# PSUM re-partition: transposes and pair maps share one ring of three two-bank buffers, the z accumulator becomes a single bank, and the tail banks are reassigned

A Trainium2 kernel in raw Bass, reviewed for correctness before it was run.

## The reference

~~~python
import numpy as np
import jax
import jax.numpy as jnp
def _softmax(x, axis=-1):
    return jax.nn.softmax(x, axis=axis)
def _gelu(x):
    return jax.nn.gelu(x, approximate=True)
def _silu(x):
    return jax.nn.silu(x)
def _sigmoid(x):
    return jax.nn.sigmoid(x)
def _layernorm(x, axis=-1, eps=1e-05):
    m = jnp.mean(x, axis=axis, keepdims=True)
    v = jnp.var(x, axis=axis, keepdims=True)
    return (x - m) / jnp.sqrt(v + eps)
def _scatter_add(tgt, idx, src, axis=0):
    return tgt.at[idx].add(src)
def _segment_sum(src, seg, n):
    return jax.ops.segment_sum(src, seg, n)
kernel_name = 'mk_dlrm_tower_d1_rec_r8_0eab2f'
def setup_inputs(seed: int=0):
    np.random.seed(seed)
    _w = jnp.asarray
    def _rec_inputs():
        import jax
        import jax.numpy as jnp
        _tk = jax.random.key(seed)
        dense_ctx = jax.random.normal(jax.random.fold_in(_tk, 190), (512, 16), jnp.float32)
        ids = jnp.stack([jax.random.randint(jax.random.fold_in(_tk, 200 + f), (512,), 0, v, jnp.int32) for f, v in enumerate([1250, 1250, 125000, 12500, 12500, 125000, 12500, 12500, 12500, 1000, 1250, 1000, 1000, 1250, 1000, 12500, 125000, 12500, 12500, 1250, 12500, 125000, 1250, 1000, 12500, 125000, 1250, 1000, 1000, 1250, 1250, 125000, 12500, 1000, 1000, 1000, 1250, 1250, 12500, 1250])], axis=1)
        tbl_0 = 0.05 * jax.random.normal(jax.random.fold_in(_tk, 500 + 0), (1250, 32), jnp.float32)
        tbl_1 = 0.05 * jax.random.normal(jax.random.fold_in(_tk, 500 + 1), (1250, 32), jnp.float32)
        tbl_2 = 0.05 * jax.random.normal(jax.random.fold_in(_tk, 500 + 2), (125000, 32), jnp.float32)
        tbl_3 = 0.05 * jax.random.normal(jax.random.fold_in(_tk, 500 + 3), (12500, 32), jnp.float32)
        tbl_4 = 0.05 * jax.random.normal(jax.random.fold_in(_tk, 500 + 4), (12500, 32), jnp.float32)
        tbl_5 = 0.05 * jax.random.normal(jax.random.fold_in(_tk, 500 + 5), (125000, 32), jnp.float32)
        tbl_6 = 0.05 * jax.random.normal(jax.random.fold_in(_tk, 500 + 6), (12500, 32), jnp.float32)
        tbl_7 = 0.05 * jax.random.normal(jax.random.fold_in(_tk, 500 + 7), (12500, 32), jnp.float32)
        tbl_8 = 0.05 * jax.random.normal(jax.random.fold_in(_tk, 500 + 8), (12500, 32), jnp.float32)
        tbl_9 = 0.05 * jax.random.normal(jax.random.fold_in(_tk, 500 + 9), (1000, 32), jnp.float32)
        tbl_10 = 0.05 * jax.random.normal(jax.random.fold_in(_tk, 500 + 10), (1250, 32), jnp.float32)
        tbl_11 = 0.05 * jax.random.normal(jax.random.fold_in(_tk, 500 + 11), (1000, 32), jnp.float32)
        tbl_12 = 0.05 * jax.random.normal(jax.random.fold_in(_tk, 500 + 12), (1000, 32), jnp.float32)
        tbl_13 = 0.05 * jax.random.normal(jax.random.fold_in(_tk, 500 + 13), (1250, 32), jnp.float32)
        tbl_14 = 0.05 * jax.random.normal(jax.random.fold_in(_tk, 500 + 14), (1000, 32), jnp.float32)
        tbl_15 = 0.05 * jax.random.normal(jax.random.fold_in(_tk, 500 + 15), (12500, 32), jnp.float32)
        tbl_16 = 0.05 * jax.random.normal(jax.random.fold_in(_tk, 500 + 16), (125000, 32), jnp.float32)
        tbl_17 = 0.05 * jax.random.normal(jax.random.fold_in(_tk, 500 + 17), (12500, 32), jnp.float32)
        tbl_18 = 0.05 * jax.random.normal(jax.random.fold_in(_tk, 500 + 18), (12500, 32), jnp.float32)
        tbl_19 = 0.05 * jax.random.normal(jax.random.fold_in(_tk, 500 + 19), (1250, 32), jnp.float32)
        tbl_20 = 0.05 * jax.random.normal(jax.random.fold_in(_tk, 500 + 20), (12500, 32), jnp.float32)
        tbl_21 = 0.05 * jax.random.normal(jax.random.fold_in(_tk, 500 + 21), (125000, 32), jnp.float32)
        tbl_22 = 0.05 * jax.random.normal(jax.random.fold_in(_tk, 500 + 22), (1250, 32), jnp.float32)
        tbl_23 = 0.05 * jax.random.normal(jax.random.fold_in(_tk, 500 + 23), (1000, 32), jnp.float32)
        tbl_24 = 0.05 * jax.random.normal(jax.random.fold_in(_tk, 500 + 24), (12500, 32), jnp.float32)
        tbl_25 = 0.05 * jax.random.normal(jax.random.fold_in(_tk, 500 + 25), (125000, 32), jnp.float32)
        tbl_26 = 0.05 * jax.random.normal(jax.random.fold_in(_tk, 500 + 26), (1250, 32), jnp.float32)
        tbl_27 = 0.05 * jax.random.normal(jax.random.fold_in(_tk, 500 + 27), (1000, 32), jnp.float32)
        tbl_28 = 0.05 * jax.random.normal(jax.random.fold_in(_tk, 500 + 28), (1000, 32), jnp.float32)
        tbl_29 = 0.05 * jax.random.normal(jax.random.fold_in(_tk, 500 + 29), (1250, 32), jnp.float32)
        tbl_30 = 0.05 * jax.random.normal(jax.random.fold_in(_tk, 500 + 30), (1250, 32), jnp.float32)
        tbl_31 = 0.05 * jax.random.normal(jax.random.fold_in(_tk, 500 + 31), (125000, 32), jnp.float32)
        tbl_32 = 0.05 * jax.random.normal(jax.random.fold_in(_tk, 500 + 32), (12500, 32), jnp.float32)
        tbl_33 = 0.05 * jax.random.normal(jax.random.fold_in(_tk, 500 + 33), (1000, 32), jnp.float32)
        tbl_34 = 0.05 * jax.random.normal(jax.random.fold_in(_tk, 500 + 34), (1000, 32), jnp.float32)
        tbl_35 = 0.05 * jax.random.normal(jax.random.fold_in(_tk, 500 + 35), (1000, 32), jnp.float32)
        tbl_36 = 0.05 * jax.random.normal(jax.random.fold_in(_tk, 500 + 36), (1250, 32), jnp.float32)
        tbl_37 = 0.05 * jax.random.normal(jax.random.fold_in(_tk, 500 + 37), (1250, 32), jnp.float32)
        tbl_38 = 0.05 * jax.random.normal(jax.random.fold_in(_tk, 500 + 38), (12500, 32), jnp.float32)
        tbl_39 = 0.05 * jax.random.normal(jax.random.fold_in(_tk, 500 + 39), (1250, 32), jnp.float32)
        _rk = jax.random.fold_in(_tk, 7)
        W_top1 = 0.0354441 * jax.random.normal(jax.random.fold_in(_tk, 801), (796, 512), jnp.float32)
        W_top2 = 0.0441942 * jax.random.normal(jax.random.fold_in(_tk, 802), (512, 256), jnp.float32)
        W_top3 = 0.0625 * jax.random.normal(jax.random.fold_in(_tk, 803), (256, 1), jnp.float32)
        b_top1 = jnp.zeros((512,), jnp.float32)
        b_top2 = jnp.zeros((256,), jnp.float32)
        return (dense_ctx, ids, tbl_0, tbl_1, tbl_2, tbl_3, tbl_4, tbl_5, tbl_6, tbl_7, tbl_8, tbl_9, tbl_10, tbl_11, tbl_12, tbl_13, tbl_14, tbl_15, tbl_16, tbl_17, tbl_18, tbl_19, tbl_20, tbl_21, tbl_22, tbl_23, tbl_24, tbl_25, tbl_26, tbl_27, tbl_28, tbl_29, tbl_30, tbl_31, tbl_32, tbl_33, tbl_34, tbl_35, tbl_36, tbl_37, tbl_38, tbl_39, W_top1, b_top1, W_top2, b_top2, W_top3)
    dense_ctx, ids, tbl_0, tbl_1, tbl_2, tbl_3, tbl_4, tbl_5, tbl_6, tbl_7, tbl_8, tbl_9, tbl_10, tbl_11, tbl_12, tbl_13, tbl_14, tbl_15, tbl_16, tbl_17, tbl_18, tbl_19, tbl_20, tbl_21, tbl_22, tbl_23, tbl_24, tbl_25, tbl_26, tbl_27, tbl_28, tbl_29, tbl_30, tbl_31, tbl_32, tbl_33, tbl_34, tbl_35, tbl_36, tbl_37, tbl_38, tbl_39, W_top1, b_top1, W_top2, b_top2, W_top3 = _rec_inputs()
    def _L0_rec_setup():
        import jax, jax.numpy as jnp
        import numpy as np
        NUM_FIELDS = 40
        _I_IDX, _J_IDX = np.triu_indices(NUM_FIELDS, k=1)
        key = jax.random.key(seed)
        k1, k2 = jax.random.split(key)
        batch, num_fields, embed_dim = (1024, NUM_FIELDS, 32)
        num_interactions = num_fields * (num_fields - 1) // 2
        embeddings = jax.random.normal(k1, (batch, num_fields, embed_dim), dtype=jnp.float32)
        W = jax.random.normal(k2, (num_interactions, embed_dim, embed_dim), dtype=jnp.float32)
        return {'embeddings': embeddings, 'W': W}
    _L0_rec_all = _L0_rec_setup()
    _L0_rec_in = {k: v for k, v in _L0_rec_all.items() if k in ('W',)}
    del _L0_rec_all
    return {'dense_ctx': dense_ctx, 'ids': ids, 'tbl_0': tbl_0, 'tbl_1': tbl_1, 'tbl_2': tbl_2, 'tbl_3': tbl_3, 'tbl_4': tbl_4, 'tbl_5': tbl_5, 'tbl_6': tbl_6, 'tbl_7': tbl_7, 'tbl_8': tbl_8, 'tbl_9': tbl_9, 'tbl_10': tbl_10, 'tbl_11': tbl_11, 'tbl_12': tbl_12, 'tbl_13': tbl_13, 'tbl_14': tbl_14, 'tbl_15': tbl_15, 'tbl_16': tbl_16, 'tbl_17': tbl_17, 'tbl_18': tbl_18, 'tbl_19': tbl_19, 'tbl_20': tbl_20, 'tbl_21': tbl_21, 'tbl_22': tbl_22, 'tbl_23': tbl_23, 'tbl_24': tbl_24, 'tbl_25': tbl_25, 'tbl_26': tbl_26, 'tbl_27': tbl_27, 'tbl_28': tbl_28, 'tbl_29': tbl_29, 'tbl_30': tbl_30, 'tbl_31': tbl_31, 'tbl_32': tbl_32, 'tbl_33': tbl_33, 'tbl_34': tbl_34, 'tbl_35': tbl_35, 'tbl_36': tbl_36, 'tbl_37': tbl_37, 'tbl_38': tbl_38, 'tbl_39': tbl_39, 'W_top1': W_top1, 'b_top1': b_top1, 'W_top2': W_top2, 'b_top2': b_top2, 'W_top3': W_top3, 'L0_rec_W': _L0_rec_in['W']}
def reference(dense_ctx, ids, tbl_0, tbl_1, tbl_2, tbl_3, tbl_4, tbl_5, tbl_6, tbl_7, tbl_8, tbl_9, tbl_10, tbl_11, tbl_12, tbl_13, tbl_14, tbl_15, tbl_16, tbl_17, tbl_18, tbl_19, tbl_20, tbl_21, tbl_22, tbl_23, tbl_24, tbl_25, tbl_26, tbl_27, tbl_28, tbl_29, tbl_30, tbl_31, tbl_32, tbl_33, tbl_34, tbl_35, tbl_36, tbl_37, tbl_38, tbl_39, W_top1, b_top1, W_top2, b_top2, W_top3, L0_rec_W):
    import jax
    import jax.numpy as jnp
    def _L0_rec_ref(embeddings, W):
        import jax, jax.numpy as jnp
        import numpy as np
        NUM_FIELDS = 40
        _I_IDX, _J_IDX = np.triu_indices(NUM_FIELDS, k=1)
        vi = embeddings[:, _I_IDX, :]
        vj = embeddings[:, _J_IDX, :]
        return jnp.einsum('bke,kef,bkf->bk', vi, W, vj)
    e = jnp.stack([tbl_0[ids[:, 0]], tbl_1[ids[:, 1]], tbl_2[ids[:, 2]], tbl_3[ids[:, 3]], tbl_4[ids[:, 4]], tbl_5[ids[:, 5]], tbl_6[ids[:, 6]], tbl_7[ids[:, 7]], tbl_8[ids[:, 8]], tbl_9[ids[:, 9]], tbl_10[ids[:, 10]], tbl_11[ids[:, 11]], tbl_12[ids[:, 12]], tbl_13[ids[:, 13]], tbl_14[ids[:, 14]], tbl_15[ids[:, 15]], tbl_16[ids[:, 16]], tbl_17[ids[:, 17]], tbl_18[ids[:, 18]], tbl_19[ids[:, 19]], tbl_20[ids[:, 20]], tbl_21[ids[:, 21]], tbl_22[ids[:, 22]], tbl_23[ids[:, 23]], tbl_24[ids[:, 24]], tbl_25[ids[:, 25]], tbl_26[ids[:, 26]], tbl_27[ids[:, 27]], tbl_28[ids[:, 28]], tbl_29[ids[:, 29]], tbl_30[ids[:, 30]], tbl_31[ids[:, 31]], tbl_32[ids[:, 32]], tbl_33[ids[:, 33]], tbl_34[ids[:, 34]], tbl_35[ids[:, 35]], tbl_36[ids[:, 36]], tbl_37[ids[:, 37]], tbl_38[ids[:, 38]], tbl_39[ids[:, 39]]], axis=1)
    z = _L0_rec_ref(e, L0_rec_W)
    z = z.reshape(z.shape[0], -1)
    h = jnp.concatenate([z, dense_ctx], axis=1)
    h = jnp.maximum(h @ W_top1 + b_top1, 0.0)
    h = jnp.maximum(h @ W_top2 + b_top2, 0.0)
    y = h @ W_top3
    return y
_drawn_inputs = setup_inputs
def setup_inputs(seed=0):
    import zlib
    import numpy as np
    out = dict(_drawn_inputs(seed))
    spreads = {'b_top1': (0.0, 0.1), 'b_top2': (0.0, 0.1)}
    factors = {}
    for name, (base, spread) in spreads.items():
        noise = np.random.default_rng([zlib.crc32(name.encode()), seed]).standard_normal(out[name].shape)
        drawn = base * np.exp(spread * noise) if base else spread * noise
        out[name] = jnp.asarray(drawn.astype(out[name].dtype))
    for name, factor in factors.items():
        out[name] = (out[name] * factor).astype(out[name].dtype)
    return out
~~~

## The kernel before

This version passed the check below.

~~~python
from contextlib import ExitStack
import concourse.bass as bass
import numpy as np
from concourse import mybir
F32 = mybir.dt.float32
F32R = mybir.dt.float32r
I32 = mybir.dt.int32
ALU = mybir.AluOpType
ACT = mybir.ActivationFunctionType
P = 128
BATCH = 512
CHUNKS = BATCH // P
FIELDS = 40
DIM = 32
SLOTS = P // DIM
QUADS = FIELDS // SLOTS
CTX = 16
HID1, HID2 = 512, 256
M1, M2 = HID1 // P, HID2 // P
ORDER = list(range(FIELDS))
RING_U = 2
RING_P = 4
RING_ROWS = 12
RING_SPLIT = 3
RING_STREAM = 6
SPLIT_AT = (-1, 0, 4, 8, 12)
EARLY_FROM = 16
LIN_EVERY = (1, 1)
RING_W = 3
WCHUNKS = 5
def plan():
    ops_of = []
    for n in range(FIELDS):
        q, r = divmod(n, SLOTS)
        full = [(Q, [(n, tuple(range(SLOTS)))]) for Q in range(q)]
        ops = [full[i:i + 2] for i in range(0, len(full), 2)]
        if r == SLOTS - 1:
            a = SLOTS * q
            ops.append([(q, [(a + 3, (0, 1, 2))]), (q, [(a + 1, (0,)), (a + 2, (1,)), (a, (2,))])])
        ops_of.append(ops)
    return ops_of
OPS_OF = plan()
OPS = [op for ops in OPS_OF for op in ops]
TILES = [tile for op in OPS for tile in op]
FIRST_TILE = [sum(len(op) for op in OPS[:o]) for o in range(len(OPS))]
BLOCKS = [(t, stream, slots) for t, (quad, blocks) in enumerate(TILES) for stream, slots in blocks]
WBLOCKS = len(BLOCKS) // WCHUNKS
WPART = WBLOCKS // SLOTS
assert WBLOCKS * WCHUNKS == len(BLOCKS) and WPART * SLOTS == WBLOCKS
GROUP = DIM // SLOTS
ZTILE = SLOTS * GROUP
ZTILES = -(-len(TILES) // ZTILE)
CTX_ROW = 2 * SLOTS
assert (len(TILES) - ZTILE * (ZTILES - 1)) == CTX_ROW and CTX_ROW + CTX <= DIM
def z_place(t):
    return t // ZTILE, t % SLOTS, t % ZTILE // SLOTS
def pair_index(i, j):
    return i * FIELDS - i * (i + 1) // 2 + j - i - 1
def build(nc, ctx_rows, ids, tables, w_pairs, eye, selectors, w1, b1, w2, b2, w3, out):
    with ExitStack() as ctx:
        def sb(name, shape, dt=F32):
            return ctx.enter_context(nc.sbuf_tensor(name, shape, dt))
        def ps(name, shape):
            return ctx.enter_context(nc.psum_tensor(name, shape, F32))
        def sem(name):
            return ctx.enter_context(nc.semaphore(name))
        idx = sb("idx", [P, CHUNKS, FIELDS], I32)
        rows = sb("rows", [P, CHUNKS, RING_ROWS, DIM])
        split = sb("split", [P, RING_SPLIT, CHUNKS, 4, DIM], F32R)
        emb = sb("emb", [P, QUADS, BATCH])
        stream = sb("stream", [P, RING_STREAM, BATCH], F32R)
        wdense = sb("wdense", [P, 2, WPART * P])
        whi = sb("whi", [P, 2, WPART * P])
        wstack = sb("wstack", [P, RING_W, WBLOCKS * P], F32R)
        prod = sb("prod", [P, RING_P, 2 * BATCH])
        zt = sb("zt", [P, ZTILES, BATCH])
        w1_sb = sb("w1_sb", [P, ZTILES, HID1])
        w2_sb = sb("w2_sb", [P, M1, HID2])
        w3_sb = sb("w3_sb", [P, M2])
        b1_sb = sb("b1_sb", [P, M1])
        b2_sb = sb("b2_sb", [P, M2])
        ctx_sb = sb("ctx_sb", [DIM, BATCH])
        eye_sb = sb("eye_sb", [P, P])
        eye_r = sb("eye_r", [P, P], F32R)
        sel = sb("sel", [P, GROUP, DIM])
        h1 = sb("h1", [P, M1, BATCH])
        h2 = sb("h2", [P, M2, BATCH])
        y_sb = sb("y_sb", [1, BATCH])
        u_ps = [ps(f"u_ps{i}", [P, 2 * BATCH]) for i in range(RING_U)]
        z_ps = [ps(f"z_ps{i}", [P, BATCH]) for i in range(2)]
        turn_ps = ps("turn_ps", [P, BATCH])
        lin_ps = ps("lin_ps", [P, BATCH])
        ids_loaded = sem("ids_loaded")
        const_loaded = sem("const_loaded")
        mlp_loaded = sem("mlp_loaded")
        wload = [sem(f"wload{i}") for i in range(WCHUNKS)]
        wstacked = [sem(f"wstacked{i}") for i in range(WCHUNKS)]
        gathered = [sem(f"gathered{n}") for n in range(FIELDS)]
        eye_ready = sem("eye_ready")
        whi_done = sem("whi_done")
        wlo_done = sem("wlo_done")
        hi_done = sem("hi_done")
        lo_done = sem("lo_done")
        turned = sem("turned")
        landed = sem("landed")
        mapped = sem("mapped")
        weighted = sem("weighted")
        summed = sem("summed")
        ctx_placed = sem("ctx_placed")
        z_saved = sem("z_saved")
        lin_done = sem("lin_done")
        lin_saved = sem("lin_saved")
        last_added = sem("last_added")
        h1_ready = sem("h1_ready")
        h2_done = sem("h2_done")
        h2_ready = sem("h2_ready")
        y_done = sem("y_done")
        y_saved = sem("y_saved")
        stored = sem("stored")
        turn_of, turns = {}, 0
        for n in range(FIELDS):
            turn_of["field", n] = turns
            turns += 1
            if n % SLOTS == SLOTS - 1:
                turn_of["quad", n // SLOTS] = turns
                turns += 1
        op_index, o = [], 0
        for ops in OPS_OF:
            op_index.append(list(range(o, o + len(ops))))
            o += len(ops)
        NOPS = o
        LAST = NOPS - 1
        def op_of_tile(t):
            return max(o for o in range(NOPS) if FIRST_TILE[o] <= t)
        def last_op_of_chunk(c):
            return op_of_tile(BLOCKS[WBLOCKS * (c + 1) - 1][0])
        PARTS = [(0, 1, 2), (3, 4)]
        TAIL = (5, 6)
        turn_before = [max(op_index[n - 1][0], op_index[n - 1][-1] - 1) if n and op_index[n - 1] else
                       op_index[n][0] if op_index[n] else 0 for n in range(FIELDS)]
        for n in range(1, FIELDS):
            turn_before[n] = max(turn_before[n], turn_before[n - 1])
        turn_steps = [(turn_before[n] - 0.5, n, "turn", n) for n in range(FIELDS)]
        land_steps = [(turn_before[n] - 0.5, n, "land", n) for n in range(FIELDS)]
        for q in range(QUADS):
            n = SLOTS * q + SLOTS - 1
            at = max(turn_before[n] - 0.5, op_index[n][-1] - 3.5)
            turn_steps.append((at, n + 0.5, "turn_quad", q))
            land_steps.append((at, n + 0.5, "land_quad", q))
        hi_steps, lo_steps = [], []
        for n in range(FIELDS):
            behind = turn_before[max(n - 1, 0)] - 0.5
            early = n >= EARLY_FROM
            hi_steps.append((max(turn_before[n] - 5.5, behind), n - 1.5 if early else n - 0.5, "split", n))
            lo_steps.append((max(turn_before[n] - 3.5, behind), n - 0.5, "split", n))
        op_steps = [(o, 0, "op", o) for o in range(NOPS)]
        weight_steps = [(turn_before[max(n, 0)] - 0.5, n - 0.25, "weights", c) for c, n in enumerate(SPLIT_AT)]
        lin_steps, lin_save_steps = [], []
        for part, ks in enumerate(PARTS):
            at = op_of_tile(ZTILE * (ks[-1] + 1) - 1) + 5
            for m in range(M1):
                for k in ks:
                    lin_steps.append((at + 0.2, 0, "layer1", (part, m, k)))
                    at += LIN_EVERY[part]
                lin_save_steps.append((at - LIN_EVERY[part] + 1.2, 0, "save1", (part, m)))
                at += 1
        sums_after = {o: [s for s in (o - 3, o - 2) if s >= 0] for o in range(1, NOPS, 2)}
        left_sums = [o for o in range(NOPS) if not any(o in x for x in sums_after.values())]
        z_steps = [(o + 0.3, 0, "save_z", t // ZTILE) for o, sums in sums_after.items() for s in sums
                   for t in range(FIRST_TILE[s], FIRST_TILE[s] + len(OPS[s])) if (t + 1) % ZTILE == 0]
        def last_op_of_quad(q):
            return op_index[SLOTS * q + SLOTS - 1][-1]
        free = u_ps[(LAST - 1) % 2]
        tail_ps = [lin_ps[:], turn_ps[:], free[:, :BATCH], free[:, BATCH:]]
        block = ctx.enter_context(nc.Block())
        @block.sync
        def _(sp):
            sp.dma_start(idx[:], ids.rearrange("(c p) f -> p c f", p=P)).then_inc(ids_loaded, 16)
            def load_weights(c):
                if c >= 2:
                    sp.wait_ge(wstacked[c - 2], 16 * SLOTS * SLOTS)
                sp.dma_start(wdense[:, c % 2, :], w_pairs[c]).then_inc(wload[c], 16)
            def stack_weights(c):
                sp.wait_ge(whi_done, c + 1)
                sp.wait_ge(wlo_done, c + 1)
                if c >= RING_W:
                    sp.wait_ge(mapped, last_op_of_chunk(c - RING_W) + 1)
                n = WPART * P
                for k, part in enumerate((whi, wdense, whi, wdense)):
                    for q in range(SLOTS):
                        sp.dma_start(wstack[DIM * k:DIM * (k + 1), c % RING_W, q * n:(q + 1) * n].bitcast(F32),
                                     part[DIM * q:DIM * (q + 1), c % 2, :]).then_inc(wstacked[c], 16)
            load_weights(0)
            sp.dma_start(eye_sb[:], eye).then_inc(const_loaded, 16)
            sp.dma_start(sel[:], selectors).then_inc(const_loaded, 16)
            sp.dma_start(ctx_sb[:], ctx_rows).then_inc(const_loaded, 16)
            load_weights(1)
            for c in range(WCHUNKS):
                if c == RING_W:
                    sp.dma_start(w1_sb[:], w1.rearrange("k p n -> p k n")).then_inc(mlp_loaded, 16)
                    sp.dma_start(w2_sb[:], w2.rearrange("(k p) n -> p k n", p=P)).then_inc(mlp_loaded, 16)
                    sp.dma_start(w3_sb[:], w3).then_inc(mlp_loaded, 16)
                    sp.dma_start(b1_sb[:], b1).then_inc(mlp_loaded, 16)
                    sp.dma_start(b2_sb[:], b2).then_inc(mlp_loaded, 16)
                stack_weights(c)
                if c + 2 < WCHUNKS:
                    load_weights(c + 2)
            sp.wait_ge(y_saved, 1)
            sp.dma_start(out.rearrange("b o -> o b"), y_sb[:]).then_inc(stored, 16)
            sp.wait_ge(stored, 16)
        @block.gpsimd
        def _(pool):
            pool.wait_ge(ids_loaded, 16)
            for n, f in enumerate(ORDER):
                if n >= RING_ROWS and n % SLOTS == 0:
                    pool.wait_ge(turned, turn_of["quad", (n - RING_ROWS) // SLOTS] + 1)
                for c in range(CHUNKS):
                    nc.gpsimd.indirect_dma_start(
                        rows[:, c, n % RING_ROWS, :], None, tables[f],
                        bass.IndirectOffsetOnAxis(ap=idx[:, c, f:f + 1], axis=0)).then_inc(gathered[n], 16)
        @block.scalar
        def _(act):
            def weights(c):
                act.wait_ge(wload[c], 16)
                nc.scalar.activation(whi[:, c % 2, :].bitcast(F32R), wdense[:, c % 2, :], ACT.Copy).then_inc(whi_done, 1)
            def split_field(n):
                if n >= RING_SPLIT:
                    act.wait_ge(turned, turn_of["field", n - RING_SPLIT] + 1)
                act.wait_ge(gathered[n], 16 * CHUNKS)
                twice = rows[:, :, n % RING_ROWS, :].unsqueeze(2).to_broadcast([P, CHUNKS, 2, DIM])
                nc.scalar.activation(split[:, n % RING_SPLIT, :, 0:2, :], twice, ACT.Copy).then_inc(hi_done, 1)
            def land(n):
                if n >= RING_STREAM:
                    act.wait_ge(mapped, last_op_of_quad((n - RING_STREAM) // SLOTS) + 1)
                act.wait_ge(turned, turn_of["field", n] + 1)
                nc.scalar.activation(stream[:, n % RING_STREAM, :], turn_ps[:], ACT.Copy).then_inc(landed, 1)
            def land_quad(q):
                act.wait_ge(turned, turn_of["quad", q] + 1)
                nc.scalar.activation(emb[:, q, :], turn_ps[:], ACT.Copy).then_inc(landed, 1)
            def save_z(k):
                if k < ZTILES - 1:
                    act.wait_ge(summed, op_of_tile(ZTILE * (k + 1) - 1) + 1)
                else:
                    act.wait_ge(ctx_placed, 1)
                nc.scalar.activation(zt[:, k, :], z_ps[k % 2][:], ACT.Copy).then_inc(z_saved, 1)
            def layer1(part, m):
                if part == 0:
                    if m == 0:
                        act.wait_ge(mlp_loaded, 80)
                    act.wait_ge(lin_done, m + 1)
                    nc.scalar.activation(h1[:, m, :], lin_ps[:], ACT.Identity,
                                         bias=b1_sb[:, m:m + 1]).then_inc(lin_saved, 1)
            for _, _, kind, what in sorted(weight_steps + hi_steps + land_steps + z_steps + lin_save_steps):
                if kind == "weights":
                    weights(what)
                elif kind == "split":
                    split_field(what)
                elif kind == "land":
                    land(what)
                elif kind == "land_quad":
                    land_quad(what)
                elif kind == "save_z":
                    save_z(what)
                elif kind == "save1":
                    layer1(*what)
            save_z(ZTILES - 1)
            for m in range(M1):
                act.wait_ge(last_added, m + 1)
                nc.scalar.activation(h1[:, m, :], h1[:, m, :], ACT.Relu).then_inc(h1_ready, 1)
            for m in range(M2):
                act.wait_ge(h2_done, m + 1)
                nc.scalar.activation(h2[:, m, :], u_ps[LAST % 2][:, m * BATCH:(m + 1) * BATCH], ACT.Relu,
                                     bias=b2_sb[:, m:m + 1]).then_inc(h2_ready, 1)
        @block.vector
        def _(dve):
            dve.wait_ge(const_loaded, 48)
            nc.vector.tensor_copy(eye_r[:], eye_sb[:]).then_inc(eye_ready, 1)
            def weights(c):
                dve.wait_ge(whi_done, c + 1)
                nc.vector.tensor_tensor(wdense[:, c % 2, :].bitcast(F32R), wdense[:, c % 2, :], whi[:, c % 2, :],
                                        ALU.subtract).then_inc(wlo_done, 1)
            def split_field(n):
                dve.wait_ge(hi_done, n + 1)
                twice = rows[:, :, n % RING_ROWS, :].unsqueeze(2).to_broadcast([P, CHUNKS, 2, DIM])
                nc.vector.tensor_tensor(split[:, n % RING_SPLIT, :, 2:4, :], twice,
                                        split[:, n % RING_SPLIT, :, 0:2, :], ALU.subtract).then_inc(lo_done, 1)
            def weight_op(o):
                op = OPS[o]
                quads = [quad for quad, _ in op]
                dve.wait_ge(landed, turn_of["quad", max(quads)] + 1)
                dve.wait_ge(mapped, o + 1)
                if o >= RING_P:
                    dve.wait_ge(summed, o - RING_P + 1)
                n = len(op) * BATCH
                if quads[-1] > quads[0] or len(op) == 1:
                    slots = emb[:, quads[0]:quads[-1] + 1, :]
                else:
                    slots = emb[:, quads[0]:quads[0] + 1, :].to_broadcast([P, 2, BATCH])
                shaped = "p (t b) -> p t b"
                nc.vector.tensor_tensor(prod[:, o % RING_P, :n].rearrange(shaped, b=BATCH),
                                        u_ps[o % RING_U][:, :n].rearrange(shaped, b=BATCH), slots,
                                        ALU.mult).then_inc(weighted, 1)
            def layer1(part, m):
                if part == 1:
                    dve.wait_ge(lin_done, M1 + m + 1)
                    nc.vector.tensor_tensor(h1[:, m, :], lin_ps[:], h1[:, m, :], ALU.add).then_inc(lin_saved, 1)
            for _, _, kind, what in sorted(weight_steps + lo_steps + op_steps + lin_save_steps):
                if kind == "weights":
                    weights(what)
                elif kind == "split":
                    split_field(what)
                elif kind == "op":
                    weight_op(what)
                elif kind == "save1":
                    layer1(*what)
            for m in range(M1):
                dve.wait_ge(lin_done, len(PARTS) * M1 + m + 1)
                if m == 0:
                    dve.wait_ge(lin_saved, len(PARTS) * M1)
                nc.vector.tensor_tensor(h1[:, m, :], tail_ps[m], h1[:, m, :], ALU.add).then_inc(last_added, 1)
            dve.wait_ge(y_done, 1)
            nc.vector.tensor_copy(y_sb[:], lin_ps[0:1, :]).then_inc(y_saved, 1)
        @block.tensor
        def _(pe):
            used = [0]
            def turn(n):
                if n == 0:
                    pe.wait_ge(eye_ready, 1)
                pe.wait_ge(lo_done, n + 1)
                if n:
                    pe.wait_ge(landed, turn_of["field", n])
                for c in range(CHUNKS):
                    parts = split[:, n % RING_SPLIT, c].rearrange("p k d -> p (k d)")
                    mm = nc.tensor.matmul(turn_ps[:, c * P:(c + 1) * P], parts, eye_r[:], start=True, stop=True)
                mm.then_inc(turned, 1)
            def turn_quad(q):
                first = SLOTS * q % RING_ROWS
                pe.wait_ge(landed, turn_of["quad", q])
                for c in range(CHUNKS):
                    quad = rows[:, c, first:first + SLOTS, :].rearrange("p r d -> p (r d)")
                    mm = nc.tensor.matmul(turn_ps[:, c * P:(c + 1) * P], quad, eye_sb[:], start=True, stop=True)
                mm.then_inc(turned, 1)
            def map_op(o):
                if o >= RING_U:
                    pe.wait_ge(weighted, o - RING_U + 1)
                for i, (quad, blocks) in enumerate(OPS[o]):
                    for b, (n, slots) in enumerate(blocks):
                        c, w = divmod(used[0], WBLOCKS)
                        if w == 0:
                            pe.wait_ge(wstacked[c], 16 * SLOTS * SLOTS)
                        pe.wait_ge(landed, turn_of["field", n] + 1)
                        mm = nc.tensor.matmul(u_ps[o % RING_U][:, i * BATCH:(i + 1) * BATCH],
                                              wstack[:, c % RING_W, w * P:(w + 1) * P],
                                              stream[:, n % RING_STREAM, :],
                                              start=b == 0, stop=b == len(blocks) - 1)
                        used[0] += 1
                return mm
            def sum_op(o):
                pe.wait_ge(weighted, o + 1)
                for i in range(len(OPS[o])):
                    t = FIRST_TILE[o] + i
                    k, g, m = z_place(t)
                    if t % ZTILE == 0 and k >= 2:
                        pe.wait_ge(z_saved, k - 1)
                    last = m == GROUP - 1 or (t >= len(TILES) - SLOTS and g > 0)
                    mm = nc.tensor.matmul(z_ps[k % 2][DIM * g:DIM * (g + 1), :], sel[:, m, :],
                                          prod[:, o % RING_P, i * BATCH:(i + 1) * BATCH], start=m == 0, stop=last)
                    if i == len(OPS[o]) - 1:
                        mm.then_inc(summed, 1)
            def layer1(bank, ks, m, start=True, stop=True):
                for k in ks:
                    mm = nc.tensor.matmul(bank, w1_sb[:, k, m * P:(m + 1) * P], zt[:, k, :],
                                          start=start and k == ks[0], stop=stop and k == ks[-1])
                return mm
            pe.wait_ge(const_loaded, 48)
            for _, _, kind, what in sorted(turn_steps + op_steps + lin_steps):
                if kind == "turn":
                    turn(what)
                elif kind == "turn_quad":
                    turn_quad(what)
                elif kind == "op":
                    map_op(what).then_inc(mapped, 1)
                    for o in sums_after.get(what, ()):
                        sum_op(o)
                elif kind == "layer1":
                    part, m, k = what
                    ks = PARTS[part]
                    if k == ks[0]:
                        pe.wait_ge(z_saved, ks[-1] + 1)
                        pe.wait_ge(mlp_loaded, 80)
                        if part or m:
                            pe.wait_ge(lin_saved, part * M1 + m)
                    mm = layer1(lin_ps[:], (k,), m, start=k == ks[0], stop=k == ks[-1])
                    if k == ks[-1]:
                        mm.then_inc(lin_done, 1)
            pe.wait_ge(z_saved, TAIL[0] + 1)
            pe.wait_ge(lin_saved, len(PARTS) * M1)
            pe.wait_ge(landed, turns)
            layer1(tail_ps[0], TAIL[:1], 0, stop=False)
            layer1(tail_ps[1], TAIL[:1], 1, stop=False)
            for o in left_sums[:-1]:
                sum_op(o)
            layer1(tail_ps[2], TAIL[:1], 2, stop=False)
            layer1(tail_ps[3], TAIL[:1], 3, stop=False)
            sum_op(LAST)
            nc.tensor.matmul(z_ps[(ZTILES - 1) % 2][0:DIM, :], eye_sb[0:DIM, 0:DIM], ctx_sb[:],
                             start=False, stop=True).then_inc(ctx_placed, 1)
            pe.wait_ge(z_saved, ZTILES)
            for m in range(M1):
                layer1(tail_ps[m], TAIL[1:], m, start=False).then_inc(lin_done, 1)
            for k in range(M1):
                pe.wait_ge(h1_ready, k + 1)
                for m in range(M2):
                    mm = nc.tensor.matmul(u_ps[LAST % 2][:, m * BATCH:(m + 1) * BATCH],
                                          w2_sb[:, k, m * P:(m + 1) * P], h1[:, k, :],
                                          start=k == 0, stop=k == M1 - 1)
                    if k == M1 - 1:
                        mm.then_inc(h2_done, 1)
            for k in range(M2):
                pe.wait_ge(h2_ready, k + 1)
                mm = nc.tensor.matmul(lin_ps[0:1, :], w3_sb[:, k:k + 1], h2[:, k, :], start=k == 0, stop=k == M2 - 1)
            mm.then_inc(y_done, 1)
def packed_weights(w):
    packed = np.zeros((len(BLOCKS), DIM, SLOTS, DIM), w.dtype)
    for b, (t, stream, slots) in enumerate(BLOCKS):
        quad = TILES[t][0]
        for s in slots:
            slot_field, stream_field = ORDER[SLOTS * quad + s], ORDER[stream]
            if slot_field < stream_field:
                packed[b, :, s] = w[pair_index(slot_field, stream_field)].T
            else:
                packed[b, :, s] = w[pair_index(stream_field, slot_field)]
    packed = packed.reshape(WCHUNKS, SLOTS, WPART, DIM, P).transpose(0, 1, 3, 2, 4)
    return np.ascontiguousarray(packed.reshape(WCHUNKS, P, WPART * P))
def packed_layer1(w):
    packed = np.zeros((ZTILES, P, w.shape[1]), w.dtype)
    for t, stream, slots in BLOCKS:
        k, g, m = z_place(t)
        for s in slots:
            i, j = sorted((ORDER[SLOTS * TILES[t][0] + s], ORDER[stream]))
            packed[k, DIM * g + SLOTS * m + s] = w[pair_index(i, j)]
    packed[ZTILES - 1, CTX_ROW:CTX_ROW + CTX] = w[FIELDS * (FIELDS - 1) // 2:]
    return packed
def kernel(**inputs):
    import concourse.bacc as bacc
    from concourse.bass_utils import run_bass_kernel_spmd
    ctx_rows = np.zeros((DIM, BATCH), np.float32)
    ctx_rows[CTX_ROW:CTX_ROW + CTX] = np.asarray(inputs["dense_ctx"]).T
    selectors = np.zeros((P, GROUP, DIM), np.float32)
    for p in range(P):
        selectors[p, np.arange(GROUP), SLOTS * np.arange(GROUP) + p // DIM] = 1
    arrays = {
        "ctx_rows": ctx_rows,
        "ids": np.asarray(inputs["ids"]),
        **{f"table{f}": np.asarray(inputs[f"tbl_{f}"]) for f in range(FIELDS)},
        "w_pairs": packed_weights(np.asarray(inputs["L0_rec_W"])),
        "eye": np.eye(P, dtype=np.float32),
        "selectors": selectors,
        "w1": packed_layer1(np.asarray(inputs["W_top1"])),
        "b1": np.ascontiguousarray(np.asarray(inputs["b_top1"]).reshape(M1, P).T),
        "w2": np.asarray(inputs["W_top2"]),
        "b2": np.ascontiguousarray(np.asarray(inputs["b_top2"]).reshape(M2, P).T),
        "w3": np.ascontiguousarray(np.asarray(inputs["W_top3"]).reshape(M2, P).T),
    }
    nc = bacc.Bacc("TRN2", target_bir_lowering=False, num_devices=1)
    aps = {name: nc.dram_tensor(name, a.shape, mybir.dt.from_np(a.dtype), kind="ExternalInput").ap()
           for name, a in arrays.items()}
    out = nc.dram_tensor("y", (BATCH, 1), F32, kind="ExternalOutput").ap()
    tables = [aps.pop(f"table{f}") for f in range(FIELDS)]
    build(nc, tables=tables, out=out, **aps)
    results = run_bass_kernel_spmd(nc, [arrays], core_ids=[0])
    return results.results[0]["y"]
~~~

## The change

The change pools PSUM so that the transposes and the bilinear map ops draw from one ring of three two-bank buffers in the order in which TensorE issues them, instead of two map buffers and one transpose bank. Each use of the ring waits only for the consumer of the use three places earlier, so transposes no longer queue behind one another and the maps get a deeper pipeline. The bank this costs comes from the z accumulator, which becomes single-buffered, with the first sum of each z tile waiting for the previous tile's save. Apart from `lin_ps`, the closing MLP takes its banks from the last three ring slots.

~~~diff
--- before.py
+++ after.py
@@ -17,9 +17,9 @@
 CTX = 16
 HID1, HID2 = 512, 256
 M1, M2 = HID1 // P, HID2 // P
 ORDER = list(range(FIELDS))
-RING_U = 2
+RING_BANKS = 3
 RING_P = 4
 RING_ROWS = 12
 RING_SPLIT = 3
 RING_STREAM = 6
@@ -85,11 +85,10 @@
         sel = sb("sel", [P, GROUP, DIM])
         h1 = sb("h1", [P, M1, BATCH])
         h2 = sb("h2", [P, M2, BATCH])
         y_sb = sb("y_sb", [1, BATCH])
-        u_ps = [ps(f"u_ps{i}", [P, 2 * BATCH]) for i in range(RING_U)]
-        z_ps = [ps(f"z_ps{i}", [P, BATCH]) for i in range(2)]
-        turn_ps = ps("turn_ps", [P, BATCH])
+        ring_ps = [ps(f"ring_ps{i}", [P, 2 * BATCH]) for i in range(RING_BANKS)]
+        z_ps = ps("z_ps", [P, BATCH])
         lin_ps = ps("lin_ps", [P, BATCH])
         ids_loaded = sem("ids_loaded")
         const_loaded = sem("const_loaded")
         mlp_loaded = sem("mlp_loaded")
@@ -167,12 +166,19 @@
         sums_after = {o: [s for s in (o - 3, o - 2) if s >= 0] for o in range(1, NOPS, 2)}
         left_sums = [o for o in range(NOPS) if not any(o in x for x in sums_after.values())]
         z_steps = [(o + 0.3, 0, "save_z", t // ZTILE) for o, sums in sums_after.items() for s in sums
                    for t in range(FIRST_TILE[s], FIRST_TILE[s] + len(OPS[s])) if (t + 1) % ZTILE == 0]
+        pe_steps = sorted(turn_steps + op_steps + lin_steps)
+        uses = [(kind, what) for _, _, kind, what in pe_steps if kind != "layer1"]
+        ring_of = {use: ring_ps[i % RING_BANKS] for i, use in enumerate(uses)}
+        before_in_ring = {use: uses[i - RING_BANKS] for i, use in enumerate(uses) if i >= RING_BANKS}
         def last_op_of_quad(q):
             return op_index[SLOTS * q + SLOTS - 1][-1]
-        free = u_ps[(LAST - 1) % 2]
-        tail_ps = [lin_ps[:], turn_ps[:], free[:, :BATCH], free[:, BATCH:]]
+        assert uses[-3:] == [("op", LAST - 2), ("op", LAST - 1), ("op", LAST)]
+        older, old, newest = (ring_of["op", o] for o in (LAST - 2, LAST - 1, LAST))
+        tail_ps = [lin_ps[:], older[:, :BATCH], older[:, BATCH:], old[:, :BATCH]]
+        h2_ps = [old[:, BATCH:], newest[:, BATCH:]]
+        y_ps = newest[0:1, :BATCH]
         block = ctx.enter_context(nc.Block())
         @block.sync
         def _(sp):
             sp.dma_start(idx[:], ids.rearrange("(c p) f -> p c f", p=P)).then_inc(ids_loaded, 16)
@@ -232,18 +238,18 @@
             def land(n):
                 if n >= RING_STREAM:
                     act.wait_ge(mapped, last_op_of_quad((n - RING_STREAM) // SLOTS) + 1)
                 act.wait_ge(turned, turn_of["field", n] + 1)
-                nc.scalar.activation(stream[:, n % RING_STREAM, :], turn_ps[:], ACT.Copy).then_inc(landed, 1)
+                nc.scalar.activation(stream[:, n % RING_STREAM, :], ring_of["turn", n][:, :BATCH], ACT.Copy).then_inc(landed, 1)
             def land_quad(q):
                 act.wait_ge(turned, turn_of["quad", q] + 1)
-                nc.scalar.activation(emb[:, q, :], turn_ps[:], ACT.Copy).then_inc(landed, 1)
+                nc.scalar.activation(emb[:, q, :], ring_of["turn_quad", q][:, :BATCH], ACT.Copy).then_inc(landed, 1)
             def save_z(k):
                 if k < ZTILES - 1:
                     act.wait_ge(summed, op_of_tile(ZTILE * (k + 1) - 1) + 1)
                 else:
                     act.wait_ge(ctx_placed, 1)
-                nc.scalar.activation(zt[:, k, :], z_ps[k % 2][:], ACT.Copy).then_inc(z_saved, 1)
+                nc.scalar.activation(zt[:, k, :], z_ps[:], ACT.Copy).then_inc(z_saved, 1)
             def layer1(part, m):
                 if part == 0:
                     if m == 0:
                         act.wait_ge(mlp_loaded, 80)
@@ -268,9 +274,9 @@
                 act.wait_ge(last_added, m + 1)
                 nc.scalar.activation(h1[:, m, :], h1[:, m, :], ACT.Relu).then_inc(h1_ready, 1)
             for m in range(M2):
                 act.wait_ge(h2_done, m + 1)
-                nc.scalar.activation(h2[:, m, :], u_ps[LAST % 2][:, m * BATCH:(m + 1) * BATCH], ACT.Relu,
+                nc.scalar.activation(h2[:, m, :], h2_ps[m], ACT.Relu,
                                      bias=b2_sb[:, m:m + 1]).then_inc(h2_ready, 1)
         @block.vector
         def _(dve):
             dve.wait_ge(const_loaded, 48)
@@ -297,9 +303,9 @@
                 else:
                     slots = emb[:, quads[0]:quads[0] + 1, :].to_broadcast([P, 2, BATCH])
                 shaped = "p (t b) -> p t b"
                 nc.vector.tensor_tensor(prod[:, o % RING_P, :n].rearrange(shaped, b=BATCH),
-                                        u_ps[o % RING_U][:, :n].rearrange(shaped, b=BATCH), slots,
+                                        ring_of["op", o][:, :n].rearrange(shaped, b=BATCH), slots,
                                         ALU.mult).then_inc(weighted, 1)
             def layer1(part, m):
                 if part == 1:
                     dve.wait_ge(lin_done, M1 + m + 1)
@@ -318,39 +324,45 @@
                 if m == 0:
                     dve.wait_ge(lin_saved, len(PARTS) * M1)
                 nc.vector.tensor_tensor(h1[:, m, :], tail_ps[m], h1[:, m, :], ALU.add).then_inc(last_added, 1)
             dve.wait_ge(y_done, 1)
-            nc.vector.tensor_copy(y_sb[:], lin_ps[0:1, :]).then_inc(y_saved, 1)
+            nc.vector.tensor_copy(y_sb[:], y_ps).then_inc(y_saved, 1)
         @block.tensor
         def _(pe):
             used = [0]
+            def ring_free(use):
+                if use in before_in_ring:
+                    kind, what = before_in_ring[use]
+                    if kind == "op":
+                        pe.wait_ge(weighted, what + 1)
+                    else:
+                        pe.wait_ge(landed, turn_of["field" if kind == "turn" else "quad", what] + 1)
             def turn(n):
                 if n == 0:
                     pe.wait_ge(eye_ready, 1)
                 pe.wait_ge(lo_done, n + 1)
-                if n:
-                    pe.wait_ge(landed, turn_of["field", n])
+                ring_free(("turn", n))
                 for c in range(CHUNKS):
                     parts = split[:, n % RING_SPLIT, c].rearrange("p k d -> p (k d)")
-                    mm = nc.tensor.matmul(turn_ps[:, c * P:(c + 1) * P], parts, eye_r[:], start=True, stop=True)
+                    mm = nc.tensor.matmul(ring_of["turn", n][:, c * P:(c + 1) * P], parts, eye_r[:], start=True, stop=True)
                 mm.then_inc(turned, 1)
             def turn_quad(q):
                 first = SLOTS * q % RING_ROWS
-                pe.wait_ge(landed, turn_of["quad", q])
+                ring_free(("turn_quad", q))
                 for c in range(CHUNKS):
                     quad = rows[:, c, first:first + SLOTS, :].rearrange("p r d -> p (r d)")
-                    mm = nc.tensor.matmul(turn_ps[:, c * P:(c + 1) * P], quad, eye_sb[:], start=True, stop=True)
+                    mm = nc.tensor.matmul(ring_of["turn_quad", q][:, c * P:(c + 1) * P], quad, eye_sb[:],
+                                          start=True, stop=True)
                 mm.then_inc(turned, 1)
             def map_op(o):
-                if o >= RING_U:
-                    pe.wait_ge(weighted, o - RING_U + 1)
+                ring_free(("op", o))
                 for i, (quad, blocks) in enumerate(OPS[o]):
                     for b, (n, slots) in enumerate(blocks):
                         c, w = divmod(used[0], WBLOCKS)
                         if w == 0:
                             pe.wait_ge(wstacked[c], 16 * SLOTS * SLOTS)
                         pe.wait_ge(landed, turn_of["field", n] + 1)
-                        mm = nc.tensor.matmul(u_ps[o % RING_U][:, i * BATCH:(i + 1) * BATCH],
+                        mm = nc.tensor.matmul(ring_of["op", o][:, i * BATCH:(i + 1) * BATCH],
                                               wstack[:, c % RING_W, w * P:(w + 1) * P],
                                               stream[:, n % RING_STREAM, :],
                                               start=b == 0, stop=b == len(blocks) - 1)
                         used[0] += 1
@@ -359,12 +371,12 @@
                 pe.wait_ge(weighted, o + 1)
                 for i in range(len(OPS[o])):
                     t = FIRST_TILE[o] + i
                     k, g, m = z_place(t)
-                    if t % ZTILE == 0 and k >= 2:
-                        pe.wait_ge(z_saved, k - 1)
+                    if t % ZTILE == 0 and k:
+                        pe.wait_ge(z_saved, k)
                     last = m == GROUP - 1 or (t >= len(TILES) - SLOTS and g > 0)
-                    mm = nc.tensor.matmul(z_ps[k % 2][DIM * g:DIM * (g + 1), :], sel[:, m, :],
+                    mm = nc.tensor.matmul(z_ps[DIM * g:DIM * (g + 1), :], sel[:, m, :],
                                           prod[:, o % RING_P, i * BATCH:(i + 1) * BATCH], start=m == 0, stop=last)
                     if i == len(OPS[o]) - 1:
                         mm.then_inc(summed, 1)
             def layer1(bank, ks, m, start=True, stop=True):
@@ -372,9 +384,9 @@
                     mm = nc.tensor.matmul(bank, w1_sb[:, k, m * P:(m + 1) * P], zt[:, k, :],
                                           start=start and k == ks[0], stop=stop and k == ks[-1])
                 return mm
             pe.wait_ge(const_loaded, 48)
-            for _, _, kind, what in sorted(turn_steps + op_steps + lin_steps):
+            for _, _, kind, what in pe_steps:
                 if kind == "turn":
                     turn(what)
                 elif kind == "turn_quad":
                     turn_quad(what)
@@ -394,32 +406,32 @@
                     if k == ks[-1]:
                         mm.then_inc(lin_done, 1)
             pe.wait_ge(z_saved, TAIL[0] + 1)
             pe.wait_ge(lin_saved, len(PARTS) * M1)
-            pe.wait_ge(landed, turns)
             layer1(tail_ps[0], TAIL[:1], 0, stop=False)
+            pe.wait_ge(weighted, LAST - 1)
             layer1(tail_ps[1], TAIL[:1], 1, stop=False)
             for o in left_sums[:-1]:
                 sum_op(o)
             layer1(tail_ps[2], TAIL[:1], 2, stop=False)
             layer1(tail_ps[3], TAIL[:1], 3, stop=False)
             sum_op(LAST)
-            nc.tensor.matmul(z_ps[(ZTILES - 1) % 2][0:DIM, :], eye_sb[0:DIM, 0:DIM], ctx_sb[:],
+            nc.tensor.matmul(z_ps[0:DIM, :], eye_sb[0:DIM, 0:DIM], ctx_sb[:],
                              start=False, stop=True).then_inc(ctx_placed, 1)
             pe.wait_ge(z_saved, ZTILES)
             for m in range(M1):
                 layer1(tail_ps[m], TAIL[1:], m, start=False).then_inc(lin_done, 1)
             for k in range(M1):
                 pe.wait_ge(h1_ready, k + 1)
                 for m in range(M2):
-                    mm = nc.tensor.matmul(u_ps[LAST % 2][:, m * BATCH:(m + 1) * BATCH],
+                    mm = nc.tensor.matmul(h2_ps[m],
                                           w2_sb[:, k, m * P:(m + 1) * P], h1[:, k, :],
                                           start=k == 0, stop=k == M1 - 1)
                     if k == M1 - 1:
                         mm.then_inc(h2_done, 1)
             for k in range(M2):
                 pe.wait_ge(h2_ready, k + 1)
-                mm = nc.tensor.matmul(lin_ps[0:1, :], w3_sb[:, k:k + 1], h2[:, k, :], start=k == 0, stop=k == M2 - 1)
+                mm = nc.tensor.matmul(y_ps, w3_sb[:, k:k + 1], h2[:, k, :], start=k == 0, stop=k == M2 - 1)
             mm.then_inc(y_done, 1)
 def packed_weights(w):
     packed = np.zeros((len(BLOCKS), DIM, SLOTS, DIM), w.dtype)
     for b, (t, stream, slots) in enumerate(BLOCKS):
~~~

## The check

The check is the build for the chip, then a run in the instruction-level simulator with its race detector on. The run must end, and the outputs must be finite and agree with the reference within bounds. The ways it can end:

A. it passes
B. a data race: two accesses to the same memory (SBUF, PSUM or DRAM) that nothing orders, a PSUM bank conflict among them
C. a semaphore race: a wait that different increments can meet, or an increment or clear that is not ordered with a wait and can change what the wait sees
D. deadlock or hang: instructions wait on each other for ever, whether the build finds the cycle, the simulator stops, or the run times out
E. NaN or inf turns up in an output or on the way
F. wrong values: finite, but they differ from the reference by more than the check allows
G. a read of memory that was never written or still holds another tile's data, or an access out of bounds
H. the build refuses the kernel: no space, an operand or instruction that the hardware rules do not allow, or a check of the builder such as low-precision accumulation
I. the chip stops the program with an error

## The review, before the run

**Space.** `ring_ps` takes 3 × 2 banks, and `z_ps` and `lin_ps` one each: 8 banks, which is all of PSUM. No SBUF tile changes.

**Ring order.** `uses` follows `pe_steps`, the list TensorE walks. `ring_free` waits on `weighted, what + 1` or `landed, turn_of[...] + 1`. DVE weights ops in order. ACT lands in `turn_of` order, because the land keys equal the turn keys and quad q sorts before the next field. Each slot is drained before it is rewritten. Safe.

**Ring liveness.** In the `pe_steps` loop, `sum_op(s)` runs after map op s+2 or s+3. DVE's `summed, o - RING_P + 1` therefore asks only for sums already issued when `ring_free` needs op o-3. `land` waits on a `mapped` count from a finished quad. Safe.

**Build assert.** The last quad transpose sits at 109 - 3.5 = 105.5, so `uses[-3:]` are ops 107, 108 and 109. It holds.

**Tail banks.** `weighted, LAST - 1` = 108 covers op 107 before `older` is written. `sum_op(108)` waits for 109 before `old`, and `sum_op(109)` waits for 110 before `newest`. `y_ps` and `h2_ps[1]` are different banks. Safe.

**Other SBUF rings.** `split`, `rows`, `stream` and `prod` keep their own waits on `turned`, `mapped` and `summed`. The dropped `landed` waits guarded only the old transpose bank.

**z accumulator, the place that deserves least trust.** TensorE now waits `if t % ZTILE == 0 and k: pe.wait_ge(z_saved, k)` before the first tile of z tile k. ACT saves tile k-1 after `act.wait_ge(summed, op_of_tile(ZTILE * (k + 1) - 1) + 1)`, with k there being the saved index. `summed` rises only `if i == len(OPS[o]) - 1`, once per whole op. The scheme needs every multiple of 32 to fall between two ops.

Quad q holds 4q + 2 tiles, so quads start at tiles 0, 2, 8, 18, 32, 50, 72, 98, 128 and 162. The boundaries are:
- 32: op 19 holds (30, 31) and op 20 starts at 32. Clean.
- 64: field 22 gives (60, 61), (62, 63), (64). Op 36 ends at 63 and op 37 is tile 64. Both are summed after op 39, and `summed` reaches 37 between them. Clean.
- 96: op 53 ends at 95, op 54 is (96, 97). Clean.
- 128: op 71 is (126, 127), op 72 starts at 128. Clean.
- 160: op 87 ends at 159, op 88 is (160, 161). Clean.
- 192: fields 36 to 38 take nine tiles each, 162–170, 171–179 and 180–188. Field 39 starts at 189 with op 104 = (189, 190) and op 105 = **(191, 192)**. This op straddles z tiles 5 and 6.

Trace `sum_op(105)`, issued after map op 107. For i = 0, tile 191 goes into z tile 5 with no increment. For i = 1, t = 192 and k = 6, so TensorE waits for `z_saved` ≥ 6.

The sixth increment comes from `save_z(5)`, where `op_of_tile(191)` is 105, so ACT waits for `summed` ≥ 106. After op 104 `summed` is 105; the 106th increment rides on the tile-192 matmul that TensorE has not issued. Neither engine can advance. DVE then stalls for `mapped` ≥ 109 and SP for `y_saved`.

The old code used `z_ps[k % 2]` and waited only for `z_saved, k - 1` = 5, so the straddling op was harmless there. With one bank the wait cannot simply be dropped, since tile 192 would overwrite `z_ps` before its save. Tile 191 needs its own increment, or the ops must be cut at the boundary.

**Numerics and layout.** Operands, dtypes and start/stop flags are unchanged. The context matmul still accumulates onto rows that tile 6 opened.

Chances: A 2%, B 2%, C 1%, D 92%, E 0.5%, F 1%, G 0.5%, H 1%, I 0%.
Forecast: D

## The result

The version deadlocked.

~~~text
DeadlockException: Deadlock detected!
simulate(): machine quiescent with 17 timeline(s) still parked — deadlock:
  core 0 I-1484: parked on SemWait { wait: SyncWait { sync_type: semaphore, id: 160, ant_name: Some("mapped"), wait_mode: sem_ge_imm, wait_value: Some(109), wait_reg: None }, receive_overhead_ns: 11 }
  core 0 I-162: parked on SemWait { wait: SyncWait { sync_type: semaphore, id: 172, ant_name: Some("y_saved"), wait_mode: sem_ge_imm, wait_value: Some(1), wait_reg: None }, receive_overhead_ns: 0 }
  core 0 I-2682: parked on DeviceAcquire { device: Engine { engine: PE, component: WAIT_STAGE }, role: OTHER, parts: DeviceParts { mask: 65535, mode: 0 } }
  core 0 I-2682: parked on SemWait { wait: SyncWait { sync_type: semaphore, id: 164, ant_name: Some("z_saved"), wait_mode: sem_ge_imm, wait_value: Some(6), wait_reg: None }, receive_overhead_ns: 29 }
  core 0 I-2684: parked on DeviceAcquire { device: Engine { engine: PE, component: WAIT_STAGE }, role: OTHER, parts: DeviceParts { mask: 65535, mode: 0 } }
  core 0 I-2737: parked on DeviceAcquire { device: Engine { engine: Activation, component: WAIT_STAGE }, role: OTHER, parts: DeviceParts { mask: 65535, mode: 0 } }
  core 0 I-2749: parked on SemWait { wait: SyncWait { sync_type: semaphore, id: 96, ant_name: Some("barrier_Pool_Activation_PE_DVE_SP_gather"), wait_mode: sem_ge_imm, wait_value: Some(4), wait_reg: None }, receive_overhead_ns: 8 }
  core 0 I-937: parked on SemWait { wait: SyncWait { sync_type: semaphore, id: 162, ant_name: Some("summed"), wait_mode: sem_ge_imm, wait_value: Some(106), wait_reg: None }, receive_overhead_ns: 8 }
  core 0 I-939: parked on DeviceAcquire { device: Engine { engine: Activation, component: WAIT_STAGE }, role: OTHER, parts: DeviceParts { mask: 65535, mode: 0 } }
  core 0 I-941: parked on DeviceAcquire { device: Engine { engine: Activation, component: WAIT_STAGE }, role: OTHER, parts: DeviceParts { mask: 65535, mode: 0 } }
  core 0 I-943: parked on DeviceAcquire { device: Engine { engine: Activation, component: WAIT_STAGE }, role: OTHER, parts: DeviceParts { mask: 65535, mode: 0 } }
  core 0 I-945: parked on DeviceAcquire { device: Engine { engine: Activation, component: WAIT_STAGE }, role: OTHER, parts: DeviceParts { mask: 65535, mode: 0 } }
  core 0 I-947: parked on DeviceAcquire { device: Engine { engine: Activation, component: WAIT_STAGE }, role: OTHER, parts: DeviceParts { mask: 65535, mode: 0 } }
  core 0 I-949: parked on DeviceAcquire { device: Engine { engine: Activation, component: WAIT_STAGE }, role: OTHER, parts: DeviceParts { mask: 65535, mode: 0 } }
[cut]
~~~

## The repair

A later version passed the same check. Against the failing version:

~~~diff
--- before.py
+++ after.py
@@ -105,6 +105,7 @@
         mapped = sem("mapped")
         weighted = sem("weighted")
         summed = sem("summed")
+        z_ended = sem("z_ended")
         ctx_placed = sem("ctx_placed")
         z_saved = sem("z_saved")
         lin_done = sem("lin_done")
@@ -171,6 +172,7 @@
         uses = [(kind, what) for _, _, kind, what in pe_steps if kind != "layer1"]
         ring_of = {use: ring_ps[i % RING_BANKS] for i, use in enumerate(uses)}
         before_in_ring = {use: uses[i - RING_BANKS] for i, use in enumerate(uses) if i >= RING_BANKS}
+        z_ends_inside = [k for k in range(ZTILES - 1) if ZTILE * (k + 1) not in FIRST_TILE]
         def last_op_of_quad(q):
             return op_index[SLOTS * q + SLOTS - 1][-1]
         assert uses[-3:] == [("op", LAST - 2), ("op", LAST - 1), ("op", LAST)]
@@ -244,7 +246,9 @@
                 act.wait_ge(turned, turn_of["quad", q] + 1)
                 nc.scalar.activation(emb[:, q, :], ring_of["turn_quad", q][:, :BATCH], ACT.Copy).then_inc(landed, 1)
             def save_z(k):
-                if k < ZTILES - 1:
+                if k in z_ends_inside:
+                    act.wait_ge(z_ended, z_ends_inside.index(k) + 1)
+                elif k < ZTILES - 1:
                     act.wait_ge(summed, op_of_tile(ZTILE * (k + 1) - 1) + 1)
                 else:
                     act.wait_ge(ctx_placed, 1)
@@ -379,6 +383,8 @@
                                           prod[:, o % RING_P, i * BATCH:(i + 1) * BATCH], start=m == 0, stop=last)
                     if i == len(OPS[o]) - 1:
                         mm.then_inc(summed, 1)
+                    elif t % ZTILE == ZTILE - 1:
+                        mm.then_inc(z_ended, 1)
             def layer1(bank, ks, m, start=True, stop=True):
                 for k in ks:
                     mm = nc.tensor.matmul(bank, w1_sb[:, k, m * P:(m + 1) * P], zt[:, k, :],
~~~

## Which parts matter

Each of these was run through the same check:

- only the part of the repair at lines 108 to 108 (from `ctx_placed = sem("ctx_placed")`) of the failing version: deadlocked, as before
- only the part of the repair at lines 174 to 174 (from `def last_op_of_quad(q):`) of the failing version: deadlocked, as before
- the repair without its part at lines 247 to 247 (from `if k < ZTILES - 1:`) of the failing version: deadlocked, as before
- the repair without its part at lines 382 to 382 (from `def layer1(bank, ks, m, start=True, stop=True):`) of the failing version: deadlocked, as before

## Why

**The fault.** The change cut the z accumulator from two banks to one. It tightened TensorE's wait to `if t % ZTILE == 0 and k:` / `pe.wait_ge(z_saved, k)`. The signal that lets ScalarE save a finished z tile stayed as it was: `summed` rises once per op, under `if i == len(OPS[o]) - 1:`. This holds only if no op spans two z tiles, and one op does.

**The arithmetic.** `ZTILE` is 32 and quad q holds 4q + 2 tiles, so fields 36, 37 and 38 take tiles 162–188 and field 39 starts at 189. Quads 0–8 use 89 ops and fields 36–38 five each, so field 39 starts at op 104 = (189, 190). Op 105 = (191, 192). Tile 191 ends z tile 5 and tile 192 opens z tile 6. The multiples 32, 64, 96, 128 and 160 are all first tiles of an op; 192 is the only one that is not.

**Code order.**
- TensorE, in `sum_op` for op 105, issued after map op 107: the matmul of tile 191 with no increment, then the wait for `z_saved` ≥ 6, then the matmul of tile 192, which raises `summed` to 106.
- ScalarE, in `save_z(5)`: the wait for `summed` ≥ op_of_tile(191) + 1 = 106, then the copy that raises `z_saved` to 6.

Each engine's increment stands behind its own wait, and each wait needs the other's increment. The old code waited for `z_saved` ≥ k - 1 = 5, whose save, `save_z(4)`, waits for the sums up to op 87, and wrote tile 192 to the other bank.

**The message.** It shows waits on `z_saved` 6 and `summed` 106. TensorE waits for `z_saved` ≥ 6 in two places, the other being `pe.wait_ge(z_saved, TAIL[0] + 1)`. The wait on `mapped` 109 decides between them. Only VectorE's `weight_op(108)` asks for 109, so op 107 had been mapped and op 108 had not, while the tail wait comes after op 109. The wait on `y_saved` is SP's, and follows from the rest.

**The repair.** `z_ends_inside` works out to [5]. The branch `elif t % ZTILE == ZTILE - 1:` / `mm.then_inc(z_ended, 1)` gives tile 191's matmul its own increment, ahead of the `z_saved` wait. `save_z(5)` now waits for `z_ended` ≥ 1 instead of `summed` ≥ 106, so the cycle is gone.

This is a cure. Tile 192 still waits until z tile 5 is saved. An increment on tile 191 covers the earlier sums of z tile 5, because the Trainium skill, in "PSUM — Partial Sum Buffer", states that matmuls complete in program order.

The runs agree. Leaving out the new wait or the new increment brings the deadlock back. The semaphore declaration alone, or the `z_ends_inside` list alone, cures nothing; they are the names the other two parts use. The repair leaves `ring_ps`, `ring_free`, `tail_ps`, `h2_ps`, `y_ps` and the dropped `pe.wait_ge(landed, turns)` as they were and the later version passed, so none of these had to change to cure the failure.

**Not settled.** The message lists I-2682 twice and is cut, and the printed lines do not explain the double entry. Dropping the `z_saved` wait instead would let tile 192, with `start=True`, write rows 0–31 of `z_ps` before the save (not run). Cutting op 105 into two ops at tile 192 is another possible cure (not run).

## On a chip

It would hang on a chip too, since the cycle lies in the code's own waits: neither engine can issue the instruction that frees the other. The Trainium skill's "Debugging Trainium Hangs" names an unsatisfiable set of semaphore waits among the usual causes of a kernel-level hang. No chip run is shown.

## The review in hindsight

The review was right in both letter and cause. The deciding step was to state what the new wait needs, "The scheme needs every multiple of 32 to fall between two ops", and then to test every multiple by counting tiles. Five were clean, and 192 fell inside op 105.

It then put the two instruction streams side by side: "the 106th increment rides on the tile-192 matmul that TensorE has not issued." The message shows those values, `z_saved` 6 and `summed` 106. It also shows the two stalls the review foretold, `mapped` 109 and `y_saved`.

Of the two cures it offered, its "Tile 191 needs its own increment" is what the later version did. No real flaw shows in the parts the runs reach.

## What to carry to other kernels

When a double buffer becomes a single one, the wait before reuse moves from the generation before last to the last one. For each such wait, find the increment that meets it and check that it does not depend on an instruction after the wait in the same engine's stream. If the increment is given once per group, count every buffer boundary against the group boundaries with real numbers; here five of six were clean and the sixth hung. For a boundary that falls inside a group, the cure run here was an increment of its own on the last write before the boundary, with the reader waiting on that one: with either half missing, this kernel deadlocked as before. Check too that this increment covers the earlier writes of the buffer, as it does here because matmuls complete in program order.
